# A change to a kernel

A Trainium2 kernel in raw Bass for eight cores. Each change is traced through the code before it is run; then its result is given, and at the end why.

## The inputs

From the reference program:

~~~python
kernel_name = 'mk_conv_preact_d2_conv_nchw256_r2_b7f186'
~~~

The reference program's inputs, by name, type and shape, before any split over the cores:

~~~text
x: float32 [16, 128, 56, 56]
L0_conv_ke_w: float32 [128, 16, 3, 3]
L0_conv_ke_g: float32 [128]
L0_conv_ke_b: float32 [128]
L0_conv_em1_w: float32 [64, 128, 1, 1]
L0_conv_em1_g: float32 [64]
L0_conv_em1_b: float32 [64]
L0_conv_em2_w: float32 [144, 32, 1, 1]
L0_conv_em2_bias: float32 [144]
L0_conv_gn_g: float32 [144]
L0_conv_gn_b: float32 [144]
L0_conv_c1_w: float32 [128, 64, 1, 1]
L0_conv_c1_g: float32 [128]
L0_conv_c1_b: float32 [128]
L0_conv_bn_g: float32 [128]
L0_conv_bn_b: float32 [128]
L0_conv_se1_w: float32 [64, 128, 1, 1]
L0_conv_se1_bias: float32 [64]
L0_conv_se_g: float32 [64]
L0_conv_se_b: float32 [64]
L0_conv_se2_w: float32 [256, 64, 1, 1]
L0_conv_se2_bias: float32 [256]
L1_conv_offset_w: float32 [18, 128, 3, 3]
L1_conv_offset_b: float32 [18]
L1_conv_deform_w: float32 [128, 128, 3, 3]
L1_conv_gn_gamma: float32 [128]
L1_conv_gn_beta: float32 [128]
~~~

## The kernel

This version passes the check below. Parts that the changes do not touch are left out, as marked.

~~~python
from contextlib import ExitStack
from itertools import groupby
import numpy as np
import concourse.bass as bass
from concourse import mybir
from concourse.alu_op_type import AluOpType as ALU
ACT = mybir.ActivationFunctionType
F32 = mybir.dt.float32
F32R = mybir.dt.float32r
BF16 = mybir.dt.bfloat16
I32 = mybir.dt.int32
C = 128
# ... lines 13 to 19 left out
CHUNKS = HW // ROWS
CPX = ROWS * HW
EPS = 1e-5
BN_SCALE = float(np.float32(1.0) / np.sqrt(np.float32(1.0 + EPS)))
HID = 64
SP = 8
KGROUPS = C // SP
# ... lines 27 to 32 left out
START = [0] + [EDGE + TSTEP * i for i in range(TILES - 2)] + [HW - EDGE]
SIZE = [EDGE] + [TSTEP] * (TILES - 2) + [EDGE]
ORDER = [1, 2, 0, *range(3, TILES - 2), TILES - 1, TILES - 2]
AXES = 2
OFFCH = AXES * TAPS
REP = 32
CROWS = 5
OFFK = 3 * REP + CROWS
OFF_ROUNDS = ((0, 1, 2, 3), (4, 5, 6))
QUARTER = 32
# ... lines 43 to 47 left out
FIRST_ROWS = tuple(len(groups[0]) * ROWS + 1 for groups in KE_GROUPS)
SLOW_ROWS = 2
SLOW_SRC = SLOW_ROWS * HW
SLOW_CHUNKS = HW // SLOW_ROWS
WIN_TILES = 4
SLOW_GROUPS = SLOW_CHUNKS // WIN_TILES
PIXW = 60
PIX_ROWS = HW // 2
PIX_RUN = PIXW // TSTEP
PIX_STEP = TSTEP * WIN_TILES
PIX_SRC = PIX_ROWS * PIXW // PIX_STEP
PIX_GROUPS = HW // PIX_ROWS * TSTEP
PIX_FIRST = 6
assert START[-2] + SIZE[-2] == START[-1]
VECS = ["ke_g", "ke_b", "c1_g", "c1_b", "em1_g", "em1_b", "bn_g", "bn_b", "se1_bias", "se_g", "se_b",
        "gn_gamma", "gn_beta", "offset_b", "em2_bias_a", "em2_bias_b", "se2_bias0", "se2_bias1"]
def pieces(size):
    out = []
    for j in range(TILES):
        n = size * SIZE[j]
        if n * TAPS <= 512:
            out.append((j, 0, TAPS))
        else:
            out += [(j, 0, 5), (j, 5, TAPS - 5)]
    return out
def last_piece(band, tile):
    return max(k for k, piece in enumerate(pieces(SIZE[band])) if piece[0] == tile)
BANDS = IMAGES * TILES
def band_of(g):
    return ORDER[g % TILES]
PARTS = [[range(0, TILES)]] * (BANDS - 1) + [[range(0, TILES // 2), range(TILES // 2, TILES)]]
LAST_AT = (6, 7, 8)
LAST_TAPS = TAPS // len(LAST_AT)
STATS_AT = 1
def new_chunks():
    need, seen = [], set()
    for s in range(TILES):
        rows = range(START[ORDER[s]], START[ORDER[s]] + SIZE[ORDER[s]])
        chunks = set(range(CHUNKS)) if s == 2 else {r // ROWS for r in rows}
        need.append(sorted(chunks - seen))
        seen |= chunks
    return need
NEW_CHUNKS = new_chunks()
def ring_uses():
    uses = [[[] for _ in range(TAPS + 1)] for _ in range(BANDS + 1)]
    work = [[[] for _ in range(TAPS + 1)] for _ in range(BANDS + 1)]
    def share(s, t, i, p, taps):
        work[s][t].append((i, p, taps))
        if taps[-1] == TAPS - 1:
            uses[s][t].append(("conv", i, p))
    for s in range(1, BANDS + 1):
        per = 1 if s < BANDS else 2
        for t in range(TAPS):
            uses[s][t].append(("sample", s - 1, t))
            if s >= 2 and t * per < TAPS:
                share(s, t, s - 2, 0, range(t * per, min(TAPS, (t + 1) * per)))
            if s == BANDS and t in LAST_AT:
                k = LAST_AT.index(t)
                share(s, t, s - 1, 0, range(k * LAST_TAPS, (k + 1) * LAST_TAPS))
        uses[s][TAPS] += [("sample", s - 1, k) for k in range(TAPS, len(pieces(SIZE[band_of(s - 1)])))]
    share(BANDS, TAPS, BANDS - 1, 1, range(TAPS))
    return uses, work
def hats_at(g, t):
    if g == BANDS or t == TAPS:
        return []
    q = g * TAPS + t
    first = [q] if q % (TILES * TAPS) == 0 else []
    return first + ([q + 1] if (q + 1) % (TILES * TAPS) else [])
RING, CONV_WORK = ring_uses()
SLOT = {use: i for i, use in enumerate(use for step in RING for at in step for use in at)}
TAP_ORDER = (0, 5, 6, 7, 8, 1, 2, 3, 4)
PAIRS, LAST_PAIRS = ((1, 2, 3), (3, 4, 5)), ((1, 2, 3), (3, 4, 5), (5, 6, 7), (7, 8, 8))
ADDS = TAPS - 1 - len(PAIRS)
IMAGE_ADDS = (CHUNKS - 1) * ADDS + TAPS - 1 - len(LAST_PAIRS)
IMAGE_PAIRS = (CHUNKS - 1) * len(PAIRS) + len(LAST_PAIRS)
def pairs_of(c):
    return LAST_PAIRS if c == CHUNKS - 1 else PAIRS
def second_of(c, p):
    return next((j for j, pair in enumerate(pairs_of(c)) if pair[1] == p), None)
def added_at(c):
    pairs = {first: at for first, _, at in pairs_of(c)}
    return [(p, pairs.get(p, p)) for p in range(1, TAPS) if second_of(c, p) is None]
def sums_to(c):
# ... lines 131 to 136 stand in the diff
ACT_CUTS = CHUNKS - EARLY
def part_b_pieces(n, c):
    out = []
    if c < CHUNKS:
        out += [("ke", n, c, row) for row in range(COLS)] + [("k", n, c), ("c1", n, c), ("v", n, c)]
    if 1 <= c <= CHUNKS:
        out += [("em1", n, c - 1), ("h", n, c - 1)]
    if c >= 2:
        out += [("em2", n, c - 2)]
    if 1 <= c <= CHUNKS:
        out += [("h_low", n, c - 1)]
    if c >= 2:
        out += [("w_stats", n, c - 2)]
    return out
def work_order():
    ke = lambda n, c: [("ke", n, c, row) for row in range(COLS)] + [("k", n, c)]
    c1 = lambda n, c: [("c1", n, c), ("v", n, c)]
    em1 = lambda n, c: [("em1", n, c), ("h", n, c)]
    em2 = lambda n, c: [("em2", n, c), ("w_stats", n, c)]
    tap = lambda n, c, *ps: [("tap", n, c, p) for p in ps]
    out = [("x_stats", 0), ("x_mean", 0), ("x_scale", 0), ("x_norm", 0), ("x_stats", 1), ("x_mean", 1), ("x_scale", 1),
           ("keep_clock", 10)]
    for c in range(CHUNKS + 2):
        turn = part_b_pieces(0, c)
        if c == 0:
            turn += [*em1(0, 0), ("keep_clock", 8)]
        elif c == 1:
            turn = [stage for stage in turn if stage[0] not in ("em1", "h")] + [("x_norm", 1)]
        out += turn
    k = ke(1, 0) + ke(1, 1)
    out += [("w_moments", 0), *k[0:4], ("w_mean", 0), ("w_var", 0), ("w_scale", 0), *[("diag", 0, p) for p in range(3)]]
    out += [("c1", 1, 0), *k[4:6], *[("rows", 0, p) for p in range(3)], ("weights", 0, 0), ("weights", 0, 1), ("w_low", 0, 0)]
    out += [("weights", 0, 2), ("w_low", 0, 1), ("w_low", 0, 2), ("v", 1, 0), *k[6:8]]
    rest = [*em1(1, 0), ("h_low", 1, 0), *c1(1, 1)]
    for s in range(2, CHUNKS + 2):
        conv, mixed = s < CHUNKS, s <= CHUNKS
        rest += ke(1, s)[:1] if conv else []
        rest += [("w_stats", 1, s - 3)] if s >= 3 else []
        rest += ke(1, s)[1:2] if conv else []
        rest += em1(1, s - 1) if mixed else []
        rest += ke(1, s)[2:] if conv else []
# ... lines 178 to 183 stand in the diff
    for u in range(CHUNKS * TAPS):
        c, p = divmod(u, TAPS)
        out += tap(0, c, p)
        if p == TAPS - 1:
            out += [("y_relu", 0, c - 1)] if c else []
# ... lines 189 to 204 stand in the diff
        early += [("y_relu", 1, c - 1)] if c else []
    steps = len(OFF_ROUNDS) * TAPS
# ... lines 207 to 217 stand in the diff
        if t == TAPS - 1:
            out += [("off_split", 0, i)]
    beside = {}
    def at(s, t, *stages):
        beside.setdefault((s, t), []).extend(stages)
    for i in range(len(OFF_ROUNDS)):
        at(0, 1 + 2 * i, ("off_reach", 0, i))
    for c in range(EARLY, CHUNKS):
        for p in range(TAPS):
            at(c - EARLY, p, *tap(1, c, p))
        at(c - EARLY, 5, ("y_relu", 1, c - 1))
    done = CHUNKS - EARLY
    at(done, 3, ("y_relu", 1, CHUNKS - 1))
    at(done, 5, ("gap", 1))
    at(done, 8, ("hidden", 1))
    at(done + 1, 1, ("logits", 1), ("exp", 1))
    at(done + 1, 2, ("att", 1))
    for i in range(CHUNKS + 2):
        at(done + 1 + (2 * i + 3) // TAPS, (2 * i + 3) % TAPS, ("x1_sum", 1, i))
    at(done + 3, 2, ("x1_moments", 1))
    at(done + 3, 3, ("x1_mean", 1))
    at(done + 3, 4, ("x1_scale", 1))
    for i in range(NORM_PIECES):
        at(done + 3, 5, ("x1_norm", 1, i))
    at(done + 3, 6, ("r_clear", 1))
    for k in range(PIX_GROUPS):
        at(done + 3 + (k + 7) // TAPS, (k + 7) % TAPS, ("pixels", 1, k))
    for t in range(TAPS):
        at(done + 3 + (t + 6) // TAPS, (t + 6) % TAPS, ("off", 1, 0, t))
    at(done + 4, 5, ("off_split", 1, 0))
    for t in range(TAPS):
        at(done + 4 + (t + 8) // TAPS, (t + 8) % TAPS, ("off", 1, 1, t))
    at(done + 5, 7, ("off_split", 1, 1))
    at(done + 4, 7, ("off_reach", 1, 0))
    at(done + 6, 0, ("off_reach", 1, 1))
    at(done + 6, 2, ("far_most",))
    at(done + 6, 4, ("far",))
    at(done + 6, 6, ("far_flag",))
    at(TILES + 2, 2, ("d_moments", 0))
    at(TILES + 2, 4, ("d_mean", 0))
    at(TILES + 2, 5, ("d_scale", 0))
    for i in range(FINISH):
        at(TILES + 3 + i // 3, 1 + 3 * (i % 3), ("finish", 0, i))
    for g in range(BANDS + 1):
        for t in range(TAPS + 1):
            out += [("step", g, t), *beside.get((g, t), [])]
    out += [("d_moments", 1), ("d_mean", 1), ("d_scale", 1), *[("finish", 1, i) for i in range(FINISH)]]
    return out
NORM_PIECES = 2
ORDER_OF_WORK = work_order()
ORDER_PLACE = {stage: i for i, stage in enumerate(ORDER_OF_WORK)}
SMALLS = ("x_mean", "w_mean", "rows", "hidden", "logits", "x1_mean", "d_mean", "far")
SMALL = {stage: i for i, stage in enumerate(stage for stage in ORDER_OF_WORK if stage[0] in SMALLS)}
ROOTS = ("x_scale", "w_scale", "x1_scale", "d_scale")
ROOT = {stage: i for i, stage in enumerate(stage for stage in ORDER_OF_WORK if stage[0] in ROOTS)}
def bank_uses():
    places, latest, taken, held = {}, {}, {}, set()
    beside_deform = [0]
    def take(use, *banks):
        before = []
        for b in banks:
            if latest.get(b) is not None and latest[b] not in before:
                before.append(latest[b])
            latest[b] = use
            taken[b] = len(places)
        places[use] = banks, before
    def side(s):
        i, beside_deform[0] = beside_deform[0], beside_deform[0] + 1
        return 6 + i % 2
    def ring(use):
        done = CHUNKS - EARLY
        banks = (4, 5)
        if use[0] == "sample":
            banks += (6,) if done <= step < done + 3 or step > done + 4 else ()
            banks += (7,) if done <= step < done + 3 or step > done + 6 else ()
        b = min((b for b in banks if b not in held), key=lambda b: taken.get(b, -1))
        take(use, b)
        return b
    step = None
    for stage, *at in ORDER_OF_WORK:
        if stage in SMALLS:
            take((stage, *at), ROW_BANKS[at[0]][at[1]] if stage == "rows" else 7)
        elif stage == "x1_mm":
            take((stage, *at), BY_PE.index(at[1]))
        elif stage == "ke" and at[2] == 0:
            take(("ke", *at[:2]), at[1] % 2 if at[0] == 0 else 0)
        elif stage == "c1":
            take(("c1", *at), 2 if at[0] == 0 else 4)
# ... lines 306 to 312 stand in the diff
            if n == 0:
                take(("tap", n, u), (1, 2, 5)[u % 3])
            else:
                take(("tap", n, u), u % 4 if step is None else side(step))
        elif stage == "pixels":
            take((stage, *at), 6)
        elif stage == "off" and at[2] == 0:
            take(("off", *at[:2]), 4 + at[1] if at[0] == 0 else 7)
        elif stage == "step":
            step, t = at
            for q in hats_at(step, t):
                take(("hats", q), 2 * (q % 2), 2 * (q % 2) + 1)
            for use in RING[step][t]:
                if use[0] == "sample":
                    ring(use)
            for i, p, taps in CONV_WORK[step][t]:
                if taps[0] == 0:
                    held.add(ring(("conv", i, p)))
                if taps[-1] == TAPS - 1:
                    b = places["conv", i, p][0][0]
                    held.discard(b)
                    taken[b] = len(places)
    return places
BANKS = bank_uses()
class Steps:
    def __init__(self, sem, per):
        self.sem, self.per = sem, per
    def value(self, image, k):
        return image * self.per + k
def build(nc, dram):
    x_d, out_d = dram["x"], dram["out"]
    ctx = ExitStack()
    with ctx:
        def sb(name, shape, dt=F32, scope=ctx):
            return scope.enter_context(nc.sbuf_tensor(name, shape, dt))
        def sem(name, per=0):
            s = ctx.enter_context(nc.semaphore(name))
            return Steps(s, per)
        ident = sb("ident", [C, C])
        pair_avg = sb("pair_avg", [C, C])
        ones = sb("ones_sb", [C, C])
        with ExitStack() as part_b:
            ke_w = sb("ke_w_sb", [STAGED, QUARTERS, COLS, QUARTER], scope=part_b)
            c1_w = sb("c1_w_sb", [C, C], scope=part_b)
            em1_w = sb("em1_w_sb", [C, 2, C], scope=part_b)
            em2_w = sb("em2_w_sb", [C, TAPS * KGROUPS], scope=part_b)
            em2_hi = sb("em2_hi", [C, TAPS * KGROUPS], F32R, scope=part_b)
            em2_lo = sb("em2_lo", [C, TAPS * KGROUPS], F32R, scope=part_b)
            gsel = sb("gsel_sb", [C, C], scope=part_b)
        gT_1 = sb("gT_1", [SRC, TILES, C])
        part_b_end = sb("part_b_end", [C, 48])
        last_tap = slice(0, KGROUPS)
        inv_hi = sb("inv_hi", [C, TAPS, C], F32R)
        inv_lo = sb("inv_lo", [C, TAPS, C], F32R)
        off_w = sb("off_w", [C, TAPS, REP])
        def_w = sb("def_w", [C, TAPS, C])
        se1_w = sb("se1_w_sb", [C, HID])
        se2_w = sb("se2_w_sb", [HID, 2, C])
        vecs = sb("vecs", [C, len(VECS)])
        gn3 = sb("gn3", [C, 3, TAPS])
        sel = sb("sel", [OFFK, OFFCH, SRC], BF16)
        slow_bias = sb("slow_bias", [SLOW_SRC, SLOW_CHUNKS])
        bns = sb("bns", [C, 6])
        half_neg = sb("half_neg", [C, 1])
        idle = sb("idle", [C, 4])
        x_0 = sb("x_0", [C, PIX])
        x_1 = sb("x_1", [C, PIX])
        k_im = sb("k_im", [C, PIX])
        y_im = sb("y_im", [C, PIX])
        h_im = sb("h_im", [C, PIX], F32R)
        d_im = sb("d_im", [C, PIX])
        xp_wide = sb("xp", [C, PADW * PIXW])
        vp = sb("vp", [C, PADW, PADW])
        xp1 = sb("xp1", [C, PADW, PIXW])
        xp = xp_wide[:, 0:PADW * PADW].rearrange("p (h w) -> p h w", w=PADW)
        xp1_1 = xp_wide[:, :].rearrange("p (h w) -> p h w", w=PIXW)
        rounds = len(OFF_ROUNDS)
        st = sb("st", [C, CHUNKS, 6])
        st2 = sb("st2", [C, CHUNKS, 6])[last_tap]
        std = sb("std", [C, TILES, 6])
# ... lines 393 to 404 left out
        gap = sb("gap", [C, 4])
        att = sb("att", [C, 8])
# ... lines 407 to 417 left out
        S = sb("S", [C, s_edge + s_mid])
# ... lines 419 to 443 left out
        rests_of = tuple(ap.rearrange("p (r q) -> p r q", r=rounds)
                         for ap in (d_im[:, 3 * CPX:(3 + rounds) * CPX], k_im[:, 0:rounds * CPX]))
        h_full = y_im[HID:C, 0:2 * CPX].rearrange("p (t q) -> p t q", t=2)
        diag = y_im[:, 2 * CPX:2 * CPX + TAPS * C].rearrange("p (t c) -> p t c", t=TAPS)
# ... lines 448 to 454 left out
        bank = [pair[i // 2][:, i % 2, :] for i in range(8)]
# ... lines 456 to 494 left out
        em2_mm = sem("em2_mm", CHUNKS)
# ... lines 496 to 554 left out
        def vec(name, n=C):
            return vecs[0:n, VECS.index(name):VECS.index(name) + 1]
# ... lines 557 to 567 left out
        def add_of(c, p):
            return [product for product, _ in added_at(c)].index(p)
# ... lines 570 to 579 left out
        def part_of(i, p):
            rows = SIZE[band_of(i)]
            tiles = PARTS[i][p]
            return rows * START[tiles[0]], rows * sum(SIZE[j] for j in tiles), rows
# ... lines 584 to 610 left out
        def offsets_third(engine, ops, n, i, parts, rests):
            rows = len(OFF_ROUNDS[i]) * REP
            second, third, rest = parts[0:rows, 1, i, :], parts[0:rows, 2, i, :], rests[0:rows, i, :]
            engine.wait_ge(off_mid.sem, off_mid.value(n, i + 1))
            ops.tensor_tensor(third, rest, second, ALU.subtract).then_inc(off_ready.sem, 1)
        def offsets_split(engine, ops, n, i, parts, rests):
            rows = len(OFF_ROUNDS[i]) * REP
            engine.wait_ge(off_rest.sem, off_rest.value(n, i + 1))
            ops.tensor_copy(parts[0:rows, 1, i, :], rests[0:rows, i, :]).then_inc(off_mid.sem, 1)
# ... lines 620 to 622 left out
        def _(sp):
# ... lines 624 to 626 left out
            def stage_image(n):
                for g, (cs, b) in enumerate(zip(KE_GROUPS[n], KE_BUFFER[n])):
# ... lines 629 to 636 left out
                    for i in range(QUARTERS):
                        rows = xp_of[n][i * QUARTER:(i + 1) * QUARTER].rearrange("p h w -> p (h w)")
                        for col in range(COLS):
                            at = cs[0] * ROWS * PADW + col
                            sp.dma_start(stage[b][col * QUARTER:(col + 1) * QUARTER, i, 0:size], rows[:, at:at + size]
# ... lines 642 to 671 left out
            def store_out(n, d, index, ends):
                at = 0
                for end in ends:
                    sp.wait_ge(y2_ready.sem, y2_ready.value(n, end))
                    sp.dma_start(out_d[index][:, at * CPX:end * CPX], d[:, at * CPX:end * CPX]).then_inc(out_stored.sem, 16)
# ... lines 677 to 715 left out
        def _(pool):
# ... lines 717 to 749 left out
            kinds = {"x_scale": GN_X, "w_scale": GN_W, "x1_scale": GN_X1, "d_scale": GN_D}
            for stage_name, *at in ORDER_OF_WORK:
                if stage_name in kinds:
                    root(at[0], ROOT[(stage_name, *at)], kinds[stage_name])
                    if (stage_name, *at) == ("x1_scale", 1):
# ... lines 755 to 764 left out
                elif stage_name == "r_clear":
# ... lines 766 to 786 left out
        def _(act):
            act.wait_ge(pool_set.sem, N_POOL)
            nc.scalar.activation(idle[:, 0:1], half_neg[:], ACT.Relu)
            def normalise_x(n):
                act.wait_ge(xp_scale.sem, n + 1)
                for rows in (slice(0, FIRST_ROWS[n]), slice(FIRST_ROWS[n], HW)):
                    nc.scalar.activation(inner(xp_of[n])[:, rows, :], rows3(x_of[n][:])[:, rows, :], ACT.Identity,
# ... lines 794 to 814 left out
            def w_diag(n, part):
                if part == 1:
                    act.wait_ge(gw_ready.sem, n + 1)
                for t in range(3 * part, 3 * part + 3):
                    last = nc.scalar.activation(diag[:, t, :], ident[:], ACT.Copy, scale=gw[:, 0, t:t + 1])
                last.then_inc(diag_ready.sem, 1)
            def weights_high(n, part):
                act.wait_ge(small_read.sem, SMALL["rows", n, part] + 1)
                nc.scalar.activation(inv_hi[:, 3 * part:3 * part + 3, :], w_full[:, part % 2], ACT.Copy).then_inc(w_first.sem, 1)
            def h_relu(n, c):
                u = n * CHUNKS + c
                act.wait_ge(em1_mm.sem, u + 1)
                z = bank[BANKS["em1", n, c][0][0]][:, 0:CPX]
# ... lines 828 to 832 left out
            def y_relu(n, c):
# ... lines 834 to 836 left out
            def x1_diag(n):
                act.wait_ge(att_chain.sem, att_chain.value(n + 1, 0))
                for j in range(2):
                    nc.scalar.activation(diag[:, j, :], ident[:], ACT.Copy, scale=att[:, j:j + 1]).then_inc(att_diag.sem, 1)
            def x1_keep(n, c):
                i = BY_PE.index(c)
                act.wait_ge(x1_mm.sem, i + 1)
                nc.scalar.activation(chunk(x_of[n], c), bank[BANKS["x1_mm", n, c][0][0]][:, 0:CPX], ACT.Copy).then_inc(x1_kept.sem, 1)
            def y_scale(n, i):
                if i == 0:
                    act.wait_ge(att_chain.sem, att_chain.value(n + 1, 0))
                nc.scalar.activation(chunk(y_of[n], i), chunk(y_of[n], i), ACT.Copy, scale=att[:, 0:1]).then_inc(y_scaled.sem, 1)
            def offsets_first(n, i, place, parts):
                rows = len(OFF_ROUNDS[i]) * REP
                act.wait_ge(off_mm.sem, off_mm.value(n, i + 1))
                nc.scalar.activation(parts[0:rows, 0, i, :], place[0:rows, 0:CPX], ACT.Identity,
                                     bias=vec("offset_b", rows)).then_inc(off_hi.sem, 1)
                if n == 0:
                    act.wait_ge(off_rest.sem, off_rest.value(n, i + 1))
                    nc.scalar.activation(parts[0:rows, 1, i, :], rests_of[0][0:rows, i, :], ACT.Copy).then_inc(off_mid.sem, 1)
# ... lines 857 to 869 left out
            def read_conv(i, p):
                b = band_of(i)
                _, n, rows = part_of(i, p)
                got = bank[BANKS["conv", i, p][0][0]][:, 0:n]
                to = rows3(d_of[i // TILES])[:, START[b]:START[b] + rows, :]
                act.wait_ge(slot_mm.sem, SLOT["conv", i, p] + 1)
                at = 0
                for width, run in groupby(PARTS[i][p], key=lambda j: SIZE[j]):
                    tiles = list(run)
                    x, m = START[tiles[0]], rows * width * len(tiles)
                    last = nc.scalar.activation(
                        to[:, :, x:x + width * len(tiles)].rearrange("p r (j w) -> p j r w", w=width),
                        got[:, at:at + m].rearrange("p (j r w) -> p j r w", r=rows, w=width), ACT.Copy)
                    at += m
                last.then_inc(slot_read.sem, 1)
# ... lines 885 to 908 left out
            def exponentials(n):
                act.wait_ge(logit_ready.sem, n + 1)
                nc.scalar.activation(att[:, 4:6], att[:, 2:4], ACT.Exp).then_inc(exp_ready.sem, 1)
# ... lines 912 to 915 left out
            for stage_name, *at in ORDER_OF_WORK:
# ... lines 917 to 924 left out
                elif stage_name == "diag" and at[1]:
                    w_diag(*at)
                elif stage_name == "weights":
                    weights_high(*at)
                elif stage_name == "y_relu":
                    y_relu(*at)
                elif stage_name == "exp":
                    exponentials(*at)
                elif stage_name == "x1_diag":
                    x1_diag(*at)
# ... lines 935 to 978 left out
        def _(dve):
# ... lines 980 to 989 left out
            def chain(steps, image, first=0):
                count = [first]
                def link(ins):
                    count[0] += 1
                    ins.then_inc(steps.sem, 1)
                    dve.wait_ge(steps.sem, steps.value(image, count[0]))
# ... lines 996 to 1010 left out
            def x_stats(n):
                for c in range(CHUNKS):
                    if c in (0, HALF):
                        dve.wait_ge(x_in[n][c // HALF].sem, 16)
                    last = nc.vector.bn_stats(st[:, c, :], chunk(x_of[n], c))
                link = chain(x_chain, n)
                link(last)
# ... lines 1018 to 1025 left out
            def h_low(n, c):
                u = n * CHUNKS + c
                dve.wait_ge(h_read.sem, u + 1)
                rest = chunk(h_of[n], c)[HID:C]
                nc.vector.tensor_tensor(rest, h_full[:, u % 2, :], rest, ALU.subtract).then_inc(h_ready.sem, 1)
            def w_stats(n, c):
                dve.wait_ge(em2_mm.sem, em2_mm.value(n, c + 1))
                first, second = BANKS["em2", n, c][0]
                nc.vector.bn_stats(stw[:, c, :], bank[first][:, 0:CPX])
                nc.vector.bn_stats(st2[:, c, :], bank[second][last_tap, 0:CPX]).then_inc(em2_read.sem, 1)
            def w_moments(n):
# ... lines 1037 to 1045 left out
            def w_var(n):
                group_var(chain(w_chain, n, 2), n, SMALL["w_mean", n], ROOT["w_scale", n], GN_W)
            def w_scale(n):
                link = chain(w_chain, n, 4)
                j = ROOT["w_scale", n]
# ... lines 1051 to 1056 left out
            def w_diag(n):
                for t in range(3):
                    last = nc.vector.tensor_scalar(diag[:, t, :], ident[:], gw[:, 0, t:t + 1], None, ALU.mult)
                last.then_inc(diag_first.sem, 1)
            def weights(n, part):
                i = SMALL["rows", n, part]
                taps = slice(3 * part, 3 * part + 3)
                rows = bank[BANKS["rows", n, part][0][0]]
# ... lines 1065 to 1067 left out
                nc.vector.tensor_tensor(
                    w_full[:, part % 2].rearrange("p t (g s) -> p t g s", s=SP),
                    rows[:, 0:3 * C].rearrange("p (t g s) -> p t g s", t=3, s=SP),
# ... lines 1071 to 1103 left out
            def attention_gap(n):
                link = chain(att_chain, n)
                dve.wait_ge(y_ready.sem, y_ready.value(n, CHUNKS))
                nc.vector.tensor_reduce(gap[:, 0:1], sums[:, 0, n, :], AX, ALU.add)
                link(nc.vector.tensor_reduce(gap[:, 1:2], sums[:, 1, n, :], AX, ALU.add))
                nc.vector.tensor_scalar(gap[:, 2:3], gap[:, 0:1], gap[:, 1:2], 1.0 / PIX, ALU.add, ALU.mult
                                        ).then_inc(gap_ready.sem, 1)
            def attention_hidden(n):
                i = SMALL["hidden", n]
# ... lines 1113 to 1118 left out
            def attention_logits(n):
                i = SMALL["logits", n]
                link = chain(att_chain, n, 1)
                b0 = VECS.index("se2_bias0")
                dve.wait_ge(small_mm.sem, i + 1)
                nc.vector.tensor_tensor(att[:, 0:2], small[:, 0:2], vecs[:, b0:b0 + 2], ALU.add).then_inc(small_read.sem, 1)
                dve.wait_ge(small_read.sem, i + 1)
                link(nc.vector.tensor_tensor(att[:, 6:7], att[:, 0:1], att[:, 1:2], ALU.max))
                nc.vector.tensor_scalar(att[:, 2:4], att[:, 0:2], att[:, 6:7], None, ALU.subtract
                                        ).then_inc(logit_ready.sem, 1)
            def attention_weights(n):
                link = chain(att_chain, n, 2)
                dve.wait_ge(exp_ready.sem, n + 1)
                link(nc.vector.tensor_tensor(att[:, 7:8], att[:, 4:5], att[:, 5:6], ALU.add))
                link(nc.vector.reciprocal(att[:, 7:8], att[:, 7:8]))
                link(nc.vector.tensor_scalar(att[:, 0:2], att[:, 4:6], att[:, 7:8], None, ALU.mult))
            def x1_sum(n, i):
                x = x_of[n]
                if 1 <= i <= CHUNKS:
                    c = i - 1
                    dve.wait_ge(x1_part.sem, c + 1)
                    nc.vector.scalar_tensor_tensor(chunk(x, c), chunk(k_of[n], c), att[:, 1:2], chunk(x, c), ALU.mult, ALU.add
                                                   ).then_inc(x1_ready.sem, 1)
                if i >= 2:
                    c = i - 2
                    dve.wait_ge(x1_ready.sem, CHUNKS - len(BY_PE) + c + 1)
                    last = nc.vector.bn_stats(st[:, c, :], chunk(x, c))
                    if c == CHUNKS - 1:
                        chain(x1_chain, n)(last)
            def x1_dve(c):
                x = x_of[0]
                if c in BY_PE:
                    dve.wait_ge(x1_kept.sem, BY_PE.index(c) + 1)
                    last = nc.vector.bn_stats(st[:, c, :], chunk(x, c))
                else:
                    i = c // 2
                    nc.vector.scalar_tensor_tensor(chunk(x, c), chunk(y_of[0], c), att[:, 0:1], chunk(x, c), ALU.mult, ALU.add
                                                   ).then_inc(x1_half.sem, 1)
                    dve.wait_ge(x1_half.sem, i + 1)
                    nc.vector.scalar_tensor_tensor(chunk(x, c), chunk(k_of[0], c), att[:, 1:2], chunk(x, c), ALU.mult, ALU.add
                                                   ).then_inc(x1_ready.sem, 1)
                    dve.wait_ge(x1_ready.sem, i + 1)
                    last = nc.vector.bn_stats(st[:, c, :], chunk(x, c))
                if c == BY_PE[-1]:
                    chain(x1_chain, 0)(last)
            def x1_moments(n):
                moments(chain(x1_chain, n, 1), st[:], MV_X1, x1_moments_ready)
            def x1_scale(n, i, j):
# ... lines 1167 to 1178 left out
            def offsets_rest(n, i, place, parts, rests):
                rows = len(OFF_ROUNDS[i]) * REP
                dve.wait_ge(off_hi.sem, off_hi.value(n, i + 1))
                nc.vector.scalar_tensor_tensor(rests[0:rows, i, :], place[0:rows, 0:CPX], vec("offset_b", rows), parts[0:rows, 0, i, :],
                                               ALU.add, ALU.subtract).then_inc(off_rest.sem, 1)
            def offsets_reach(n, i, parts):
                rows = len(OFF_ROUNDS[i]) * REP
                f = n * rounds + i
                nc.vector.tensor_reduce(far[0:rows, f:f + 1], parts[0:rows, 0, i, :], AX, ALU.max, apply_absolute_value=True
# ... lines 1188 to 1248 left out
            stages = {"x_stats": x_stats, "x_scale": x_scale, "h_low": h_low, "w_stats": w_stats,
                      "w_moments": w_moments, "w_var": w_var, "w_scale": w_scale, "weights": weights, "w_low": weights_low, "tap": tap,
                      "gap": attention_gap, "hidden": attention_hidden, "logits": attention_logits,
                      "att": attention_weights, "x1_sum": x1_sum, "x1_dve": lambda n, c: x1_dve(c), "x1_moments": x1_moments, "far_most": far_most, "far_flag": far_flag,
                      "step": step, "d_moments": d_moments}
            for stage_name, *at in ORDER_OF_WORK:
# ... lines 1255 to 1261 left out
                elif stage_name == "x1_scale":
                    x1_scale(*at, SMALL["x1_mean", at[0]], ROOT[here])
                elif stage_name == "diag" and at[1] == 0:
# ... lines 1265 to 1278 left out
            with dve.If(dve.value_load(flag_i[0:1, 0:1], min_val=0, max_val=C) > 0):
                for m in range(IMAGES):
# ... lines 1281 to 1284 left out
                    x1_moments(IMAGES + m)
                    x1_scale(IMAGES + m, slow_small(m), slow_root(m))
# ... lines 1287 to 1313 left out
        def _(pe):
            mm = nc.tensor.matmul
            def bank_free(*use):
                for kind, *at in BANKS[use][1]:
# ... lines 1318 to 1323 left out
                    elif kind == "em1":
                        pe.wait_ge(h_read.sem, h_read.value(at[0], at[1] + 1))
                    elif kind == "em2":
# ... lines 1327 to 1329 left out
                    elif kind == "x1_mm":
                        pe.wait_ge(x1_kept.sem, BY_PE.index(at[1]) + 1)
# ... lines 1332 to 1339 left out
            def keep_clock(times):
# ... lines 1341 to 1349 left out
            def kernel_rows(n, part):
# ... lines 1351 to 1354 left out
                place = bank[BANKS["rows", n, part][0][0]]
                mm(place[:, 0:3 * C], ones[:], diag[:, 3 * part:3 * part + 3, :].rearrange("p t c -> p (t c)"), start=True, stop=True
                   ).then_inc(small_mm.sem, 1)
            def ke(n, c, row):
# ... lines 1359 to 1365 left out
                for i in range(QUARTERS):
                    seen = stage[KE_BUFFER[n][g]][:, i, :].rearrange("p (h w) -> p h w", w=PADW)[:, top:top + ROWS, 0:HW]
                    last = mm(place[i * QUARTER:(i + 1) * QUARTER, 0:CPX], ke_w[:, i, row, :], seen,
                              start=row == 0, stop=row == COLS - 1)
                if row == COLS - 1:
                    last.then_inc(ke_mm.sem, 1)
# ... lines 1372 to 1376 left out
            def em1(n, c):
                bank_free("em1", n, c)
                pe.wait_ge(k_ready.sem, k_ready.value(n, c + 1))
                o = bank[BANKS["em1", n, c][0][0]][:, 0:CPX]
                mm(o, em1_w[:, 0, :], shifted(xp_of[n], 4, c), start=True, stop=False)
                mm(o, em1_w[:, 1, :], chunk(k_of[n], c), start=False, stop=True).then_inc(em1_mm.sem, 1)
            def em2(n, c):
                bank_free("em2", n, c)
                pe.wait_ge(h_ready.sem, h_ready.value(n, c + 1))
                first, second = BANKS["em2", n, c][0]
                for o, cols in ((bank[first][:, 0:CPX], slice(0, C)), (bank[second][last_tap, 0:CPX], slice(C, None))):
                    mm(o, em2_hi[:, cols], chunk(h_of[n], c), start=True, stop=False)
                    last = mm(o, em2_lo[:, cols], chunk(h_of[n], c), start=False, stop=True)
                last.then_inc(em2_mm.sem, 1)
# ... lines 1391 to 1400 left out
            def attention_hidden(n):
                pe.wait_ge(gap_ready.sem, n + 1)
                mm(small[0:HID, 0:1], se1_w[:], gap[:, 2:3], start=True, stop=True).then_inc(small_mm.sem, 1)
# ... lines 1404 to 1407 left out
            def x1_sums(n, c):
# ... lines 1409 to 1412 left out
                mm(place, diag[:, 0, :], chunk(y_of[n], c), start=False, stop=False)
                pe.wait_ge(att_diag.sem, 2)
                mm(place, diag[:, 1, :], chunk(k_of[n], c), start=False, stop=True).then_inc(x1_mm.sem, 1)
            def offsets(n, i, t, x, place):
# ... lines 1417 to 1420 left out
                for j, c in enumerate(OFF_ROUNDS[i]):
                    last = mm(place[j * REP:(j + 1) * REP, 0:CPX], off_w[:, t, :], shifted(x, t, c),
                              start=t == 0, stop=t == TAPS - 1)
                if t == TAPS - 1:
                    last.then_inc(off_mm.sem, 1)
# ... lines 1426 to 1437 left out
            def convolution(i, p, taps):
# ... lines 1439 to 1443 left out
                for t in taps:
                    last = mm(bank[BANKS["conv", i, p][0][0]][:, 0:n], def_w[:, t, :], samples_of(i)[:, t, at:at + n],
                              start=t == 0, stop=t == TAPS - 1)
                if taps[-1] == TAPS - 1:
                    last.then_inc(slot_mm.sem, 1)
            def pixels_first(n, k):
# ... lines 1450 to 1456 left out
                rows = xp1_of[n].rearrange("p h w -> p (h w)")
                for u in range(WIN_TILES):
                    at = (1 + PIX_ROWS * half) * PIXW + m + TSTEP * u
                    last = nc.tensor.transpose(place[0:PIX_SRC, C * u:C * (u + 1)],
                                               rows[:, at:at + PIX_STEP * (PIX_SRC - 1) + 1:PIX_STEP], ident[:])
                last.then_inc(pix_mm.sem, 1)
# ... lines 1463 to 1484 left out
            stages = {"ke": ke, "c1": c1, "em1": em1, "em2": em2, "rows": kernel_rows, "w_mean": kernel_mean, "tap": tap,
                      "hidden": attention_hidden, "logits": attention_logits, "far": far_count, "step": step, "pixels": pixels_first,
                      "x1_mm": x1_sums, "keep_clock": keep_clock}
            means = {"x_mean": (MV_X, x_moments_ready), "x1_mean": (MV_X1, x1_moments_ready),
# ... lines 1489 to 1509 left out
            with pe.If(pe.value_load(flag_i[0:1, 0:1], min_val=0, max_val=C) > 0):
# ... lines 1511 to 1513 left out
                for m in range(IMAGES):
# ... lines 1515 to 1519 left out
                    for k in range(SLOW_GROUPS):
# ... lines 1521 to 1523 left out
                        for u in range(WIN_TILES):
                            last = nc.tensor.transpose(bank[6][0:SLOW_SRC, C * u:C * (u + 1)],
                                                       win[:, k % 2, SLOW_SRC * u:SLOW_SRC * (u + 1)], ident[:])
                        last.then_inc(slow_win.sem, 1)
                    for c in range(CHUNKS):
                        for t in range(TAPS):
# ... lines 1530 to 1533 left out
                            for a in range(AXES):
                                last = mm(bank[1 - a][0:SLOW_SRC, 0:CPX], sel[:, a * TAPS + t, 0:SLOW_SRC],
                                          chunk(R_0, c, OFFK), start=True, stop=True)
                            last.then_inc(slow_bc.sem, 1)
# ... lines 1538 to 1542 left out
                        for t in range(TAPS):
                            last = mm(bank[5][:, 0:CPX], def_w[:, t, :], slow_samp[:, t, 0:CPX], start=t == 0, stop=t == TAPS - 1)
                        last.then_inc(slow_conv.sem, 1)
# ... lines 1546 to 1549 left out
def layouts(a):
# ... lines 1551 to 1562 left out
    em1 = np.zeros((C, 2, HID), f)
    em2 = np.zeros((HID, TAPS, KGROUPS), f)
    for o in range(HID):
        h = o // (HID // 2)
        em1[h * half:(h + 1) * half, :, o] = a["em1_w"][o, :, 0, 0].reshape(half, 2)
    hh = HID // 2
    for g in range(KGROUPS):
        h = g // (KGROUPS // 2)
        em2[h * hh:(h + 1) * hh, :, g] = a["em2_w"][g * TAPS:(g + 1) * TAPS, :, 0, 0].T
    d["ke_w"], d["c1_w"], d["em1_w"] = ke_w.reshape(STAGED, QUARTERS, COLS, QUARTER), c1_w, np.tile(em1, 2)
    d["em2_w"] = np.tile(em2.reshape(HID, TAPS * KGROUPS), (2, 1))
# ... lines 1574 to 1594 left out
def constants():
# ... lines 1596 to 1608 left out
    def selection(rows, sy, sx):
        s = np.zeros((OFFK, AXES, TAPS, len(sy)), f)
        for a, src in enumerate((sy, sx)):
            for t in range(TAPS):
# ... lines 1613 to 1615 left out
                s[3 * REP + rows + a, a, t] = 1.0
# ... lines 1617 to 1641 left out
~~~

## The check

Each version is built for the chip and then run in the instruction-level simulator with its race detector on. The run must end, and the outputs must be finite and agree with the reference within bounds. A version can fail by a data race, a semaphore race, a deadlock, NaN or inf, wrong values, a read of memory that it has not written, or a refusal by the build. The simulator fills memory that was never written with NaN and refuses most reads of bytes that still belong to an earlier tile.

## Change 1, to the kernel above

~~~diff
--- before.py
+++ after.py
@@ -131,6 +131,7 @@
     return min((c + 1) * ADDS, IMAGE_ADDS)
 EARLY = 3
 BESIDE_OFF = 3
+TAPS_AT = BESIDE_OFF + 3
 ROW_BANKS = ((7, 3, 6), (7, 6, 7))
 BY_PE = (1, 3, 5)
 FINISH = CHUNKS
@@ -178,6 +179,8 @@
         rest += [("h_low", 1, s - 1)] if mixed else []
         rest += c1(1, s) if conv else []
         rest += [("em2", 1, s - 2)]
+    held = rest[rest.index(("em1", 1, CHUNKS - 1)):]
+    rest = rest[:-len(held)]
     cost = {"ke": 4, "em1": 4, "c1": 2, "em2": 2}
     total = sum(cost.get(stage[0], 0) for stage in rest)
     spent = 0
@@ -189,16 +192,18 @@
         while rest and spent * (CHUNKS - 1) * TAPS <= u * total:
             spent += cost.get(rest[0][0], 0)
             out += [rest.pop(0)]
-    out += [*rest, ("w_stats", 1, CHUNKS - 1)]
-    out += [("w_moments", 1), ("w_mean", 1), ("y_relu", 0, CHUNKS - 1), ("gap", 0), ("w_var", 1), ("hidden", 0), ("w_scale", 1)]
-    out += [("logits", 0), ("exp", 0), ("att", 0), ("x1_diag", 0)]
+    out += rest
+    last = CHUNKS - 1
+    out += [*em1(1, last), ("w_stats", 1, last - 2), ("em2", 1, last - 1), ("h_low", 1, last)]
+    out += [("y_relu", 0, last), ("gap", 0), ("hidden", 0), ("logits", 0), ("exp", 0), ("att", 0), ("x1_diag", 0)]
+    beside_x1 = []
     out += [("x1_mm", 0, c) for c in BY_PE]
     for c in range(0, CHUNKS, 2):
         out += [("x1_dve", 0, c)]
         out += [("x1_dve", 0, c - 1)] if c else []
-    out += [("x1_moments", 0), ("x1_mean", 0), ("keep_clock", 5), ("x1_scale", 0)]
+    out += [*beside_x1, ("x1_moments", 0), ("x1_mean", 0), ("keep_clock", 5), ("x1_scale", 0)]
     out += [("x1_norm", 0, i) for i in range(NORM_PIECES)]
-    out += [("r_clear", 0), *[("diag", 1, p) for p in range(3)]]
+    out += [("r_clear", 0), ("w_stats", 1, last - 1)]
     early = []
     for c in range(EARLY):
         early += tap(1, c, *range(TAPS))
@@ -207,11 +212,17 @@
     for u in range(steps):
         i, t = divmod(u, TAPS)
         out += [("off", 0, i, t)]
-        if u < BESIDE_OFF:
-            out += [("rows", 1, u), ("weights", 1, u), ("w_low", 1, u)]
-        elif u % 2:
-            beside_off = (steps - BESIDE_OFF + 1) // 2
-            v = (u - BESIDE_OFF) // 2
+        if u == 0:
+            out += [("em2", 1, last), ("w_stats", 1, last), ("w_moments", 1)]
+        elif u == 1:
+            out += [("w_mean", 1), ("w_var", 1)]
+        elif u == 2:
+            out += [("w_scale", 1), *[("diag", 1, p) for p in range(3)]]
+        elif u < TAPS_AT:
+            out += [("rows", 1, u - BESIDE_OFF), ("weights", 1, u - BESIDE_OFF), ("w_low", 1, u - BESIDE_OFF)]
+        else:
+            beside_off = steps - TAPS_AT
+            v = u - TAPS_AT
             out += early[v * len(early) // beside_off:(v + 1) * len(early) // beside_off]
         if BESIDE_OFF <= u < BESIDE_OFF + PIX_GROUPS:
             out += [("pixels", 0, u - BESIDE_OFF)]
@@ -306,7 +317,7 @@
         elif stage == "em1":
             take(("em1", *at), 4 + at[1] % 2 if at[0] == 0 else 4)
         elif stage == "em2":
-            take(("em2", *at), *{(0, CHUNKS - 1): (1, 5), (1, CHUNKS - 1): (0, 4)}.get(tuple(at), (6, 3)))
+            take(("em2", *at), *{(0, CHUNKS - 1): (1, 5), }.get(tuple(at), (6, 3)))
         elif stage == "tap":
             n, c, p = at
             u = c * TAPS + p
~~~

### Trace

1. The diff, hunk by hunk.
- Adds the constant `TAPS_AT = BESIDE_OFF + 3`, which is 6.
- Cuts `held` off the tail of `rest`, from `("em1", 1, CHUNKS - 1)` on. `total` is taken after the cut.
- After the image-0 tap loop, emits `rest`, then em1/h(1,last), w_stats(1,last-2), em2(1,last-1), h_low(1,last), and then the attention chain. `w_stats` touches PSUM banks 6 and 3, `stw`, `st2` and `em2_read`.
- Adds `beside_x1 = []`. Moves w_stats(1,last-1) behind `r_clear`.
- In the off loop, u=0 carries em2(1,last), w_stats(1,last) and w_moments; u=1 w_mean and w_var; u=2 w_scale and diag; u=3..5 rows/weights/w_low; later u the early taps.
- em2(1,last) moves from banks (0,4) to (6,3).

2. Sizes. `OFF_ROUNDS` holds chunks 0..6, so CHUNKS=7 and last=6. `steps` is 18 and `TAPS_AT` is 6, so `beside_off` is 12 and v runs 0..11. At v=11 the slice ends at `12*len(early)//12`, which is all of `early`. No early tap is lost.

3. Part-B memory. `gT_1` and `part_b_end` are allocated after the `part_b` scope closes, so they lie over `em2_hi`, `em2_lo` and `gsel`. Are these weights read too late? em2(1,6) is at u=0 and w_mean(1) at u=1. The first `pixels` stage is at u=3 for image 0, and `pixels` for image 1 comes in the deform steps. PE issues its late reads before any of those transposes, and the Trainium skill says matmuls complete in program order. The lines that write `gT_1` are left out, but nothing printed places a write before u=3.

4. Order of SMALL and ROOT. Both dictionaries are numbered from `ORDER_OF_WORK`, and the Pool, DVE and PE loops walk the same list. Moving w_mean(1) and w_scale(1) behind x1_scale(0) renumbers every side alike. `w_var` passes `SMALL["w_mean", n]` and `ROOT["w_scale", n]` by name. Closed by that numbering.

5. `diag`. `x1_diag` writes `diag[:, 0]` and `diag[:, 1]`, which PE reads in x1_mm. DVE `w_diag(1)` rewrites them at u=2. Can it overtake PE? DVE first runs `x1_dve(c)` for c in 1, 3, 5, each with `dve.wait_ge(x1_kept.sem, BY_PE.index(c) + 1)`, and ACT's increment follows `x1_mm`. Those waits close it for the DVE part.

6. Which stages does the cut remove? The loop body of `rest`, run by hand:
- s=2: ke, em1(1,1), h, ke, h_low, c1, em2(1,0).
- s=3: ke, w_stats(1,0), then em1(1,2) and so on, em2(1,1).
- s=7: conv is False and mixed is True. It gives w_stats(1,4), em1(1,6), h(1,6), h_low(1,6), em2(1,5).
- s=8: it gives w_stats(1,5), em2(1,6).
So `rest.index(("em1", 1, 6))` lies one place behind w_stats(1,4). `held` is em1, h, h_low(1,6), em2(1,5), w_stats(1,5), em2(1,6), six entries. `rest` now ends with w_stats(1,4).

7. Which stages are put back by hand? em1(1,6), h(1,6), w_stats(1, last-2), em2(1,5), h_low(1,6), w_stats(1,5), em2(1,6), w_stats(1,6). With last-2 = 4, that w_stats is the entry `rest` still holds. All of `rest` is emitted, by `rest.pop(0)` and then `out += rest`. Therefore ("w_stats", 1, 4) stands in the list twice, where the old code had it once.

8. Does anything drop the duplicate? `ORDER_PLACE` is a dict and keeps one place, but `for stage_name, *at in ORDER_OF_WORK` on DVE walks the list and `stages` maps `w_stats` straight to the function. Among the printed lines nothing removes or refuses it. `w_stats` takes no bank, so `bank_uses` does not see it.

9. Counts on `em2_read`. Each `w_stats` ends with `.then_inc(em2_read.sem, 1)`. Image 0 gives 7. w_stats(1,0..3) brings 11, the first w_stats(1,4) brings 12, and the second brings 13. The wait in `bank_free` for a preceding em2 is among left-out lines, but `em2_read` is the semaphore that this reader raises. em2(1,5) takes banks (6,3), whose last user is em2(1,4), so its proper value is 7+5 = 12.

10. Is the second read of banks 6 and 3 ordered before em2(1,5)? The second w_stats(1,4) waits only for `em2_mm` at value(1,5), which em2(1,4) already met. It then reads `bank[first][:, 0:CPX]` and `bank[second][last_tap, 0:CPX]`. PE reaches em2(1,5) after em1(1,6). Its waits are `em2_read` at 12, met by the first w_stats(1,4), and `h_ready` for chunk 5, raised by h_low(1,5) earlier in DVE's list. em1(1,6) waits for `k_ready` and `h_read`, which belong to earlier work or to ACT.

11. Could PE's image-0 taps supply the order? They wait for DVE's reads of earlier taps, and DVE issues all of those before the second w_stats(1,4). None needs that second read. PE may therefore write banks 6 and 3 with em2(1,5) while DVE reads them. The Trainium skill's PSUM page says a TensorE write and a VectorE access on one bank and quadrant at once raise a collision and return wrong data.

12. The shift persists. em2(1,6), now on banks (6,3), needs w_stats(1,5) done, proper value 13. The second w_stats(1,4) already supplies 13. This is a second missing guard of the same kind, although the attention and x1 waits between may hide it. All `em2_read` increments come from one DVE queue, so no different engines compete for the threshold. The counts only run ahead, so no wait starves.

13. Weighing. Memory reuse, semaphore numbering and slices close. The duplicated w_stats(1,4) does not: its bank reads have no edge to the matmuls of em2(1,5). Wrong statistics for chunk 4 could follow, but the race detector meets the unordered PSUM accesses first. The forecast is a data race on bank 6 or bank 3.

Verdict before the run: it fails with a data race (chance of passing: 7 in 100).

### Result

The version failed with a data race.

~~~text
PsumBankConflict: PSUM bank conflict (core 0): DVE READ(pair3) and the earlier PE WRITE(pair3) both use PSUM bank 6, partitions 0-31, and nothing orders them: the earlier instruction is PE instruction #411 and engine DVE is only synchronized with PE instructions through #407.
Prior Instruction I-30204 :  PE Matmult out=[dt.float32@pair3_set:[[1024, 128], [1, 448]]] in=[dt.float32r@h_im_set+2240:[[3136, 128], [1, 448]], dt.float32r@em2_lo_set:[[144, 128], [1, 128]]] start_tensor_calc=False stop_tensor_calc=True tile_size=(128, 128) tile_position=(0, 0) 
Current Instruction I-10596 : DVE BNStats wait:S[em2_mm]>=12 out=[dt.float32@std_set+24:[[60, 128], [1, 6]]] in=[dt.float32@pair3_set:[[1024, 128], [1, 448]]] 
~~~

## Trying a fix

Steps 6, 7 and 10 found this fault. The DVE `BNStats` waiting for `em2_mm` >= 12 is the repeated `("w_stats", 1, 4)`; PE #411 is likely em2(1,5)'s `em2_lo` matmul into bank 6. The repair must leave one entry, so the hand-written copy goes.

~~~diff
--- before.py
+++ after.py
@@ -195,5 +195,5 @@
     out += rest
     last = CHUNKS - 1
-    out += [*em1(1, last), ("w_stats", 1, last - 2), ("em2", 1, last - 1), ("h_low", 1, last)]
+    out += [*em1(1, last), ("em2", 1, last - 1), ("h_low", 1, last)]
     out += [("y_relu", 0, last), ("gap", 0), ("hidden", 0), ("logits", 0), ("exp", 0), ("att", 0), ("x1_diag", 0)]
     beside_x1 = []
~~~

With one w_stats per chunk, `em2_read` reaches 12 only after the sole read of chunk 4 and 13 only after chunk 5, so the waits of em2(1,5) and em2(1,6) likely guard both banks again. The remaining risk is a second fault behind the first: rows(1,1) now alternates with pixels on bank 6, and late em2 or `diag` reads may meet buffers whose layout is left out. The single entry matches the kernel that passed, which favours a pass. Chance of passing: 77 in 100.

The patched version passed the check.

The run confirms that the repeated read was the fault; the patched version was not run on a chip. The patch cures it and gives up no part of the change: `w_stats(1, 4)` keeps its place in `rest`, and `w_stats(1, 5)` and `w_stats(1, 6)` each stand once already. That em2 waits for `em2_read` at 12 and 13 was taken from a left-out branch of `bank_free`, and the forecast says likely of it.

## Why change 1 failed

The rule is that every read of a bank must be ordered with the next matmul into it that shares a quadrant. The check enforces it, and the Trainium skill's PSUM page says a TensorE write and a VectorE read on one bank and quadrant collide when they happen at the same time. Before the change each `w_stats` stood once in the list, so its count was raised only when its chunk had been read for good.

On a chip the outcome would depend on timing: it could be a collision with wrong data, or chunk 5's statistics stored in chunk 4's place. Not run.

The trace in hindsight. The forecast of the failure was right, with the right cause. Steps 6 and 7 decided it, and steps 9 to 11 followed it to the bank.

Step 10 is false in one detail that does not change its conclusion: em1(1,6) does not wait for `h_read`. The last user of its bank 4 is c1(1,6), so `bank_free` waits for that stage's reader, which comes earlier in the list.

Step 3 rested on a guess: "so they lie over `em2_hi`, `em2_lo` and `gsel`" needs the value of TILES, which is left out. Steps 9 and 10 took the `em2_read` threshold from a left-out branch of `bank_free`; both results fit it.

Step 12's second gap recounts correctly: em2(1,6) needs 13, and the duplicate supplies it before w_stats(1,5) makes 14. The printed attention and x1 stages precede w_stats(1,5), so they do not order its read. The patched version lacks this gap, because w_stats(1,5) itself supplies 13.

To carry over. When a slice of a schedule list is re-emitted by hand, list the entries kept and the entries cut and check that each stage occurs as often as it did before. A repeated reader can read a PSUM bank that its first run has already released, and its extra count can release the bank again before the next reader is done.
